# A change to a kernel

A Trainium2 kernel in raw Bass. Each change is traced through the code before it is run; then its result is given, and at the end why.

## The inputs

The reference program's inputs, by name, type and shape:

~~~text
L0_attn_x: float32 [8, 512, 512]
L0_attn_w_attn: float32 [512, 1536]
L0_attn_b_attn: float32 [1536]
L0_attn_w_proj: float32 [512, 512]
L0_attn_b_proj: float32 [512]
L0_ffn_w_fc: float32 [2048, 512]
L0_ffn_w_proj: float32 [512, 2048]
~~~

## The kernel

This version passes the check below. Parts that the changes do not touch are left out, as marked.

~~~python
import numpy as np
from contextlib import ExitStack
import concourse.bass as bass
from concourse import mybir
BATCHES, T, E, HEADS = 8, 512, 512, 16
HD = E // HEADS
F = 4 * E
PARTS = 128
TB = T // PARTS
EC = E // PARTS
FC = F // PARTS
VW = 2 * HD + 1
# ... lines 13 to 23 left out
QK_AT = {1: (0, 0), 2: (0, 1), 3: (1, 0), 4: (1, 1), 7: (2, 0), 8: (2, 1), 11: (3, 0), 12: (3, 1)}
# ... lines 25 to 32 left out
PIECE_ORDER = tuple(MAGNITUDE_AT.values())
PAIR_AT = {0: 4, 2: 5, 4: 6, 6: 7}
PAIR2_AT = {h: PAIRS + h - 4 for h in range(4, 4 + PAIRS)}
STEP_MAX = {9: 0, 10: 1, 11: 2, 12: 3, 13: 4, 14: 5}
LATE_MAX = (6,)
EARLY = len(STEP_MAX) + len(LATE_MAX)
MAX_AT = {0: 7, 2: 8, 3: 9, 5: 10, 7: 11, 8: 12, 9: 13, 11: 14, 12: 15}
SHIFT_AT = 15
X_AT = {8: 0, 10: 1, 12: 2, 15: 3}
X_NORM_AT = 6
CONSTS = 13
def general_plan(prev, here, nxt, setup):
    uses = []
    for u in range(FC):
        uses += [("shift", 0)] if here and u == SHIFT_AT else []
        uses += [("up", u)] if prev else []
        uses += [("xT", X_AT[u])] if nxt and u in X_AT else []
    if nxt and not here:
# ... lines 51 to 59 stand in the diff
    return {name: k for k, name in enumerate(uses)}
N_FIRST = len(general_plan(False, False, True, False))
N_SETUP = len(general_plan(False, True, True, True))
N_USUAL = len(general_plan(True, True, True, False))
N_NO_NEXT = len(general_plan(True, True, False, False))
AFTER_O = N_USUAL - 1 - general_plan(True, True, True, False)["oT", 3]
# ... lines 66 to 80 stand in the diff
    if isinstance(j, int) and j == BATCHES:
        return N_FIRST + N_SETUP + N_USUAL * (BATCHES - 2) + N_NO_NEXT
    return N_USUAL * j + (N_FIRST + N_SETUP - N_USUAL)
def general_bank(j, k):
    at = general_base(j) if isinstance(j, int) else N_FIRST + N_SETUP
    return (at + k) % 3
assert N_USUAL % 3 == 0
def need(eng, semaphore, count):
    if not isinstance(count, int) or count > 0:
        eng.wait_ge(semaphore, count)
def build(nc, x, w_attn, b_attn, w_proj, b_proj, w_fc, w_down, rope, out):
    f32, f16, bf16 = mybir.dt.float32, mybir.dt.float16, mybir.dt.bfloat16
    ALU = mybir.AluOpType
    ACT = mybir.ActivationFunctionType
    AX = mybir.AxisListType
    HI, LO = 0, 1
    x_v = x.rearrange("(r p) e -> p r e", p=PARTS)
    out_v = out.rearrange("(r p) e -> r p e", p=PARTS)
    with ExitStack() as ctx:
        def sb(name, shape, dt):
            return ctx.enter_context(nc.sbuf_tensor(name, shape, dt))
        def sem(name):
            return ctx.enter_context(nc.semaphore(name))
        wa = sb("wa", [PARTS, 2, EC, 3 * E], f16)
        wp = sb("wp", [PARTS, 2, EC, E], f16)
        t1T = sb("t1T", [PARTS, EC, F], f16)
        t2T = sb("t2T", [PARTS, FC, E], f16)
        c_sum = sb("c_sum", [PARTS, E], f32)
        qk_bias = sb("qk_bias", [PARTS, 2 * EC], f32)
# ... lines 110 to 120 left out
        qk = sb("qk", [PARTS, 2, HEADS, T], f16)
        v_sb = sb("v_sb", [PARTS, TB, HEADS, VW], f16)
        qkn = sb("qkn", [PARTS, 2, 4, T], f16)
        hT = sb("hT", [PARTS, 2, FC, T], f16)
        xT = sb("xT", [PARTS, 2, EC, T], f16)
        x2T = sb("x2T", [PARTS, 2, EC, T], f16)
# ... lines 127 to 135 left out
        m_f = sb("m_f", [HEADS * TB, PARTS], f32)
        m_half = sb("m_half", [HEADS * TB, 2, PARTS], f16)
# ... lines 138 to 148 left out
        gs = sb("gs", [PARTS, 2 * EC], f32)
# ... lines 150 to 155 left out
        PIECES = EC
        len_piece = FC * E // PIECES
        stage = hT[:, :, :, :].rearrange("p a c t -> p (a c t)").bitcast(f32)
        wa_in = stage[:, 0:EC * 3 * E].rearrange("p (c n) -> p c n", c=EC)
        y_sb = stage[:, 0:2 * E].rearrange("p (r e) -> p r e", r=2)
        xres = stage[:, 2 * E:6 * E].rearrange("p (b e) -> p b e", b=TB)
        oT = hT[:, 1, 8:12, :].rearrange("p c t -> p (c t)").rearrange(
            "p (r a c t) -> p r a c t", r=2, a=2, c=EC)
# ... lines 164 to 172 left out
        x2T_junk = x2T[:, 0, :, :].rearrange("p c t -> p (c t)")
        score = [ctx.enter_context(nc.psum_tensor(f"score{i}", [PARTS, 512], f32)) for i in range(3)]
        gen = [ctx.enter_context(nc.psum_tensor(f"gen{i}", [PARTS, 512], f32)) for i in range(3)]
        pv = ctx.enter_context(nc.psum_tensor("pv", [PARTS, 512], f32))
        down = ctx.enter_context(nc.psum_tensor("down", [PARTS, 512], f32))
        SQ_STEPS = 3 * FC
        H_SUM, H_SQ = 264, 268
        x_in, xres_in = sem("x_in"), sem("xres_in")
        wv_in, wp_in, rope_in, rows_in = sem("wv_in"), sem("wp_in"), sem("rope_in"), sem("rows_in")
        wqk_in = [sem(f"wqk_in{c}") for c in range(EC)]
# ... lines 183 to 194 left out
        g_full, g_drained = sem("g_full"), sem("g_drained")
        s_full, s_drained = sem("s_full"), sem("s_drained")
# ... lines 197 to 231 left out
        def _(sp):
# ... lines 233 to 236 left out
            for c in range(EC):
# ... lines 238 to 252 left out
            sp.dma_start(qk[96:98, 1, :, :], t16[96:98, 0, :].unsqueeze(1).to_broadcast([2, HEADS, T])
                         ).then_inc(k_rows, 16)
            def iteration(j, prev, here, nxt, setup):
                G, g0 = general_plan(prev, here, nxt, setup), general_base(j)
                S, s0 = score_plan(here, nxt), score_base(j)
                if nxt and here:
                    row = TB * (j + 1) if isinstance(j, int) else sp.snap(TB * (j + 1))
                    need(sp, xn_ready, TB * (j + 1))
                    if not setup:
                        sp.wait_ge(g_full, g0 - AFTER_O)
# ... lines 263 to 270 left out
                if here:
                    sp.wait_ge(g_drained, g0 + G["shift", 0] + 1)
                    for half in (HI, LO):
# ... lines 274 to 277 left out
                def store(tb):
                    row = TB * (j - 1) + tb if isinstance(j, int) else sp.snap(TB * (j - 1) + tb)
# ... lines 280 to 282 left out
                def stack(g):
                    if here:
                        n = max(4 * g + 3, max(h for h, what in QK_AT.items() if what[0] == g) + 2)
                        sp.wait_ge(s_full, s0 + S["scores", n] + 3)
                    else:
                        sp.wait_ge(g_drained, g0 + G["qk", (g, 1)] + 1)
# ... lines 289 to 294 left out
                for g in range(4):
                    if g == 3 and here:
# ... lines 297 to 300 left out
                        row = TB * j if isinstance(j, int) else sp.snap(TB * j)
# ... lines 302 to 311 left out
        def _(pe):
            pe.wait_ge(consts, CONSTS)
            pe.wait_ge(ident_copy, 3)
            def bias_columns():
                pe.wait_ge(bias_step, 4)
                for i in range(2 * EC):
                    mm = nc.tensor.matmul(down[:, i:i + 1], b_r1[:, PARTS * i:PARTS * (i + 1)], ones32[0:1, 0:1],
                                          start=True, stop=True)
                mm.then_inc(bias_cols, 1)
# ... lines 321 to 326 left out
            def sign_turn(pair):
# ... lines 328 to 330 left out
                for k in range(2):
                    for c in range(EC):
                        at = E * k + PARTS * c
                        mm = nc.tensor.transpose(signs[:, at:at + PARTS], t16[:, k, PARTS * c:PARTS * (c + 1)],
                                                 ident16[:, :])
                mm.then_inc(sign_full, 1)
            def iteration(j, prev, here, nxt, setup):
                G, g0 = general_plan(prev, here, nxt, setup), general_base(j)
                S, s0 = score_plan(here, nxt), score_base(j)
                def claim(name, n):
                    k = G[name, n]
                    need(pe, g_drained, g0 + k - 2)
                    return gen[general_bank(j, k)]
                def drained(name, n):
                    pe.wait_ge(g_drained, g0 + G[name, n] + 1)
                def claim_score(use, i):
                    need(pe, s_drained, s0 + S[use] + i - 2)
                    return score[i]
                def turn(bank, block, n=EC):
# ... lines 350 to 358 stand in the diff
                    cols = slice(PARTS * u, PARTS * (u + 1))
                    products(bank, [(t1T[:, c, cols], x2T[:, half, c, :]) for c in range(EC) for half in (HI, LO)]
                             ).then_inc(g_full, 1)
                def hidden_sums(u):
                    drained("up", u)
                    for half in (HI, LO):
                        for tb in range(TB):
                            first, final = u == 0 and half == HI, u == FC - 1 and half == LO
                            mm = nc.tensor.matmul(pv[:, H_SUM + tb:H_SUM + tb + 1],
                                                  hT[:, half, u, PARTS * tb:PARTS * (tb + 1)], ones16[:, 0:1],
                                                  start=first and tb == 0, stop=final, skip_group_check=True)
                    if u == FC - 1:
                        mm.then_inc(hsum_full, 1)
                def square_sums():
                    pe.wait_ge(sq_step, SQ_STEPS * j if here else SQ_STEPS * (j - 1) + FC - 1)
                    for tb in range(TB):
                        mm = nc.tensor.matmul(pv[:, H_SQ + tb:H_SQ + tb + 1], acc[:, PARTS * tb:PARTS * (tb + 1)],
                                              ones32[:, 0:1], start=True, stop=True)
                    mm.then_inc(hsq_full, 1)
                def ffn_down(tb, part):
                    if part == 0:
                        need(pe, down_drained, TB * (j - 1) + tb)
                    for u in range(4 * part, 4 * part + 4):
                        for half in (HI, LO):
                            mm = nc.tensor.matmul(down[:, :], hT[:, half, u, PARTS * tb:PARTS * (tb + 1)], t2T[:, u, :],
# ... lines 384 to 394 stand in the diff
                            mm = nc.tensor.matmul(bank[:, at:at + n], qk[0:96, 0, u, PARTS * tb:PARTS * (tb + 1)],
# ... lines 396 to 402 stand in the diff
                                                qk[0:98, 0, h, t0:t1], start=start, stop=True, skip_group_check=True)
                    if h == 0:
                        pe.wait_ge(k_rows, 16)
                        pe.wait_ge(shift_rows, 32 * (j + 1))
                    bank = claim_score(("scores", h), 0)
                    nc.tensor.matmul(bank[:, :].rearrange("p (b t) -> p b t", b=TB), identb[:, :],
                                     mask_b[:, :].unsqueeze(1).to_broadcast([PARTS, TB, PARTS]),
                                     start=True, stop=False, skip_group_check=True)
                    for s in range(TB):
                        mm = part(bank, PARTS * s, s, PARTS * s, PARTS * (s + 1), False)
                    mm.then_inc(s_full, 1)
                    bank = claim_score(("scores", h), 1)
                    part(bank, 0, 0, PARTS, T, True)
                    part(bank, 384, 2, 3 * PARTS, T, False).then_inc(s_full, 1)
                    bank = claim_score(("scores", h), 2)
                    part(bank, 0, 1, 2 * PARTS, T, True).then_inc(s_full, 1)
                def weigh(h):
                    pe.wait_ge(s_drained, s0 + S["scores", h] + 3)
                    need(pe, pv_drained, HEADS * j + h)
                    if prev and here and h == SQUARES_AT:
                        square_sums()
                    for tb in range(TB):
                        for s in range(tb + 1):
                            for half in (HI, LO):
                                at = block_at(s, tb)
                                mm = nc.tensor.matmul(pv[:, VW * tb:VW * (tb + 1)],
                                                      probs[:, h % 2, half, at:at + PARTS], v_sb[:, s, h, :],
                                                      start=(s == 0 and half == HI), stop=(s == tb and half == LO))
                    mm.then_inc(pv_full, 1)
                def x_turn(tb):
                    pe.wait_ge(xn_ready, TB * (j + 1) + tb + 1)
                    bank = claim("xT", tb)
                    turn(bank, lambda c: xn[:, tb % 2, PARTS * c:PARTS * (c + 1)]).then_inc(g_full, 1)
                def values(tb):
                    if not here and tb == 0:
                        drained("xT", 3)
                    bank = claim("v", tb)
                    rows = slice(PARTS * tb, PARTS * (tb + 1))
                    cols = slice(2 * E, 3 * E)
# ... lines 442 to 458 stand in the diff
                    bank = claim("oT", tb)
                    turn(bank, lambda c: xo[:, tb, PARTS * c:PARTS * (c + 1)]).then_inc(g_full, 1)
                def project(tb):
                    if setup and tb == 0:
                        pe.wait_ge(w_ready, 3)
                    drained("oT", tb)
                    bank = claim("proj", tb)
                    products(bank, [(oT[:, tb % 2, a, c, :], wp[:, b, c, :]) for c in range(EC)
                                    for a, b in ((HI, HI), (HI, LO), (LO, HI))] + [(lift[:, :], p_bias[:, :])]
                             ).then_inc(g_full, 1)
                def x2_turn(tb):
                    pe.wait_ge(xn2_ready, TB * j + tb + 1)
                    bank = claim("x2T", tb)
                    turn(bank, lambda c: xn[:, tb % 2, PARTS * c:PARTS * (c + 1)]).then_inc(g_full, 1)
                for u in range(FC):
                    if here and u == SHIFT_AT:
                        pe.wait_ge(s_drained, s0 + S["max", HEADS - 1] + 3)
                        bank = claim("shift", 0)
                        nc.tensor.transpose(bank[:, 0:PARTS], mx[:, :], ident32[:, :]).then_inc(g_full, 1)
                    if prev:
                        if u == 0:
                            pe.wait_ge(g_drained, g0)
# ... lines 481 to 483 left out
                    if here and u in MAX_AT:
                        max_pass(MAX_AT[u])
# ... lines 486 to 489 left out
                if prev:
                    ffn_down(0, 0)
                    ffn_down(0, 1)
                    hidden_sums(FC - 2)
                    hidden_sums(FC - 1)
                if here:
                    scores(0)
                if prev:
                    ffn_down(0, 2)
                    ffn_down(0, 3)
                    if not here:
                        square_sums()
                if nxt and not here:
                    pe.wait_ge(w_low, 2)
                    for tb in range(TB):
# ... lines 505 to 524 stand in the diff
                        elif nxt:
                            values(0)
                        if setup and h == 2:
                            gamma_total(1)
# ... lines 529 to 534 stand in the diff
                    for u in range(EARLY):
                        max_pass(u, 1)
                        if u % 2 == 0:
# ... lines 538 to 544 stand in the diff
                    o_turn(2)
                    project(1)
                    o_turn(3)
                    project(2)
                    project(3)
                    if setup:
                        pe.wait_ge(sign_drained, 2 * PAIRS)
                        for u in range(FC):
                            mm = nc.tensor.matmul(down[:, :], ones16[:, :], t2T[:, u, :], start=(u == 0),
# ... lines 554 to 568 stand in the diff
            def high(out, in_, bias=None, scale=1.0):
                if bias is None:
                    return nc.scalar.activation(out, in_, ACT.Copy, scale=scale)
                return nc.scalar.activation(out, in_, ACT.Identity, bias=bias, scale=scale)
            def iteration(j, prev, here, nxt, setup):
                G, g0 = general_plan(prev, here, nxt, setup), general_base(j)
                S, s0 = score_plan(here, nxt), score_base(j)
                def filled(name, n):
                    k = G[name, n]
                    act.wait_ge(g_full, g0 + k + 1)
                    return gen[general_bank(j, k)]
                def blocks(bank, n=PARTS):
                    return bank[:, :].rearrange("p (c t) -> p c t", t=n)
                def hidden(u):
                    bank = filled("up", u)
                    nc.scalar.activation(hT[:, HI, u, :], bank[:, :], ACT.Gelu, scale=gam[:, 0:1])
# ... lines 585 to 595 left out
                def x_turned(tb):
                    high(xT[:, HI, :, PARTS * tb:PARTS * (tb + 1)], blocks(filled("xT", tb))).then_inc(xT_hi, 1)
                def values(tb):
                    bank = filled("v", tb)
                    if here and tb == 0:
                        act.wait_ge(pv_full, HEADS * (j + 1))
                    high(v_sb[:, tb, :, 0:HD], blocks(bank, HD)).then_inc(v_hi, 1)
                def queries_keys(g, which):
                    bank = filled("qk", (g, which))
                    if not here and (g, which) == (0, 0):
                        act.wait_ge(w_ready, 2)
                    if which == 0:
                        need(act, stacked[(g - 2) % 4], 192 * (j + 1 + (1 if g >= 2 else 0)))
                    high(qkn[:, g % 2, 1 + which, :], bank[:, :], bias=qk_bias[:, EC * which + g:EC * which + g + 1]
                         ).then_inc(qk_hi, 1)
                def exponents(h):
                    for i, n in enumerate(SCORE_W):
                        act.wait_ge(s_full, s0 + S["scores", h] + i + 1)
                        nc.scalar.activation(probs[:, h % 2, HI, 512 * i:512 * i + n], score[i][:, 0:n], ACT.Exp,
                                             scale=1.0 / S_UP)
                        nc.scalar.activation(score[i][:, 0:n], score[i][:, 0:n], ACT.Exp, scale=1.0 / S_UP
# ... lines 617 to 621 left out
                def o_turned(tb):
                    high(oT[:, tb % 2, HI, :, :], blocks(filled("oT", tb))).then_inc(oT_hi, 1)
                def copy_y(tb):
                    bank = filled("proj", tb)
# ... lines 626 to 639 left out
                def x2_turned(tb):
                    high(x2T[:, HI, :, PARTS * tb:PARTS * (tb + 1)], blocks(filled("x2T", tb))).then_inc(x2T_hi, 1)
# ... lines 642 to 649 left out
                def sign_turned(pair):
                    act.wait_ge(sign_full, pair + 1)
                    if pair < PAIRS:
                        at = 2 * PARTS * pair
                        dst = t1T[:, :, at:at + 2 * PARTS].rearrange("p c (k t) -> p k c t", k=2)
                        src = signs.rearrange("p (k c t) -> p k c t", k=2, c=EC)
# ... lines 656 to 662 left out
                for u in range(FC):
# ... lines 664 to 673 left out
                    if nxt and u in X_AT:
                        if X_AT[u] == 0:
                            if not here:
                                act.wait_ge(wv_in, 16)
                                high(wa[:, HI, :, 2 * E:3 * E], wa_in[:, :, 2 * E:3 * E], scale=W_UP
# ... lines 679 to 684 left out
                if nxt and not here:
                    for c in range(EC):
                        act.wait_ge(rot_done, c + 1)
                        high(wa[:, HI, c, 0:2 * E], rot1[:, c % 2, :], scale=W_UP).then_inc(wqk_hi, 1)
                        values(c)
                for h in range(HEADS):
                    if nxt and h in QK_AT:
                        queries_keys(*QK_AT[h])
                    if nxt and not here:
                        if h == 3:
                            act.wait_ge(wp_in, 16)
                            high(wp[:, HI, :, :], x1[:, :, :], scale=W_UP).then_inc(wp_hi, 1)
                        if h in MAGNITUDE_AT:
                            magnitudes(0, wfc_in, MAGNITUDE_AT[h])
                    if here and h + 1 < HEADS:
                        exponents(h + 1)
                    if setup and h == 0:
                        magnitudes(1, wdown_in, PIECES - 1)
                    if setup and h in PAIR2_AT:
                        sign_turned(PAIR2_AT[h])
                    if prev and h in FINISH_AT:
                        final(FINISH_AT[h])
                if nxt and not here:
                    for pair in range(PAIRS_BEFORE):
                        sign_turned(pair)
                if prev and not here:
                    final(3)
# ... lines 712 to 718 stand in the diff
                    if prev:
                        final(3)
                    o_turned(2)
                    copy_y(1)
                    residual(0)
                    o_turned(3)
                    copy_y(2)
                    residual(1)
                    copy_y(3)
# ... lines 728 to 741 stand in the diff
            run(act, iteration)
        @block.vector
        def _(dve):
            V = nc.vector
            def low(out, whole, hi):
                return V.tensor_tensor(out, whole, hi, ALU.subtract)
            dve.wait_ge(consts, CONSTS)
            V.tensor_copy(ident16[:, :], ident32[:, :]).then_inc(ident_copy, 1)
            V.tensor_copy(identb[:, :], ident32[:, :]).then_inc(ident_copy, 1)
            V.tensor_copy(mask_b[:, :], m_stage).then_inc(ident_copy, 1)
            def rotation(c):
                cos2 = rope_sb[:, 0:E].unsqueeze(1).to_broadcast([PARTS, 2, E])
                dve.wait_ge(wqk_in[c], 16)
                if c >= 2:
                    dve.wait_ge(w_low, 2 + c - 1)
                V.tensor_tensor(rot1[:, c % 2, :].rearrange("p (a e) -> p a e", a=2),
                                wa_in[:, c, 0:2 * E].rearrange("p (a e) -> p a e", a=2), cos2, ALU.mult
                                ).then_inc(rot_step, 1)
            def rotated_low(c):
                dve.wait_ge(wqk_hi, c + 1)
                V.scalar_tensor_tensor(out=wa[:, LO, c, 0:2 * E], in0=rot1[:, c % 2, :], scalar=W_UP,
                                       in1=wa[:, HI, c, 0:2 * E], op0=ALU.mult, op1=ALU.subtract).then_inc(w_low, 1)
            def value_weights():
                dve.wait_ge(wv_hi, 1)
                for c in range(EC):
                    last_op = V.scalar_tensor_tensor(out=wa[:, LO, c, 2 * E:3 * E], in0=wa_in[:, c, 2 * E:3 * E],
                                                     scalar=W_UP, in1=wa[:, HI, c, 2 * E:3 * E],
# ... lines 769 to 780 left out
            def biases():
                dve.wait_ge(bias_step, 3)
                dve.wait_ge(rot_cross, 2 * EC + 2)
                V.tensor_tensor(b_r1, b_r1, b_r2, ALU.add).then_inc(bias_step, 1)
            def bias_ready():
                dve.wait_ge(bias_cols, 1)
                V.tensor_scalar(qk_bias[:, :], down[:, 0:2 * EC], W_UP, None, ALU.mult).then_inc(w_ready, 1)
            def projection_weights():
                dve.wait_ge(wp_hi, 1)
                for c in range(EC):
                    last_op = V.scalar_tensor_tensor(out=wp[:, LO, c, :], in0=x1[:, c, :], scalar=W_UP,
                                                     in1=wp[:, HI, c, :], op0=ALU.mult, op1=ALU.subtract)
                last_op.then_inc(w_ready, 1)
            def iteration(j, prev, here, nxt, setup):
                G, g0 = general_plan(prev, here, nxt, setup), general_base(j)
                S, s0 = score_plan(here, nxt), score_base(j)
                def bank_of(name, n):
                    return gen[general_bank(j, G[name, n])]
# ... lines 799 to 804 left out
                def thresholds(m):
                    s0 = 1 + 5 * m
# ... lines 807 to 809 left out
                    dve.wait_ge(g_step, s0 + 1)
# ... lines 811 to 814 left out
                    V.tensor_tensor(g_sq[:, m:m + 1], gam[:, m:m + 1], gam[:, m:m + 1], ALU.mult).then_inc(g_step, 1)
                    dve.wait_ge(g_step, s0 + 4)
                    if m == 1:
                        V.reciprocal(g_sq[:, 0:1], g_sq[:, 1:2]).then_inc(g_step, 1)
                        dve.wait_ge(g_step, s0 + 5)
                        V.tensor_scalar(c_fin[:, :], g_sq[:, 0:1], EPS_LN, None, ALU.mult).then_inc(g_step, 1)
                        dve.wait_ge(g_step, s0 + 6)
                def ternary(pair):
                    for k in range(2):
                        m, u = divmod(2 * pair + k, FC)
                        dve.wait_ge(tern_half, 2 * pair + k + 1)
                        if pair and k == 0:
                            dve.wait_ge(sign_full, pair)
                        V.scalar_tensor_tensor(out=t16[:, k, :], in0=stage[:, E * u:E * (u + 1)],
                                               scalar=theta[:, m, 0:1], in1=below[:, k, :], op0=ALU.is_gt,
                                               op1=ALU.subtract).then_inc(tern_ready, 1)
# ... lines 831 to 848 stand in the diff
                    V.tensor_scalar(m_f[:, :], bank[0:HEADS * TB, 0:PARTS], -1.0 / ROW_UP, P_LIFT * S_UP / ROW_UP,
                                    ALU.mult, ALU.add).then_inc(m_neg, 1)
                    dve.wait_ge(m_neg, j + 1)
                    V.tensor_copy(m_half[:, HI, :], m_f[:, :]).then_inc(m_hi, 1)
                    dve.wait_ge(m_hi, j + 1)
                    low(m_half[:, LO, :], m_f[:, :], m_half[:, HI, :]).then_inc(g_drained, 1)
                def moments(ln, tb):
                    V.tensor_scalar(negm[:, ln, tb:tb + 1], bn[:, ln, tb, 1:2], bn[:, ln, tb, 4:5], -0.5,
                                    ALU.add, ALU.mult)
                    V.bn_aggr(mv[:, ln, tb, :], bn[:, ln, tb, :]).then_inc(mv_done[ln], 1)
                def terms(ln, tbs, *var_ops):
                    V.tensor_scalar(veps[:, ln, tbs], mv[:, ln, tbs, 1], *var_ops).then_inc(ln_terms[ln], 1)
                def x_moments(tb):
                    if tb == 0:
                        dve.wait_ge(x_in, 16 * (j + 2))
                    V.bn_stats(bn[:, LX, tb, :], xo[:, tb, :]).then_inc(bn_done[LX], 1)
                    dve.wait_ge(bn_done[LX], TB * (j + 1) + tb + 1)
                    moments(LX, tb)
                    if tb == TB - 1:
                        dve.wait_ge(mv_done[LX], TB * (j + 2))
                        terms(LX, slice(0, TB), EPS_LN, None, ALU.add)
# ... lines 870 to 876 left out
                def hidden_variance():
                    if here:
                        dve.wait_ge(pv_full, HEADS * j + SQUARES_AT + 1)
# ... lines 880 to 904 left out
                def x_low(tb):
                    dve.wait_ge(xT_hi, TB * (j + 1) + tb + 1)
                    cols = slice(PARTS * tb, PARTS * (tb + 1))
                    low(xT[:, LO, :, cols], blocks(bank_of("xT", tb)), xT[:, HI, :, cols]).then_inc(g_drained, 1)
                def v_low(tb):
                    dve.wait_ge(v_hi, TB * (j + 1) + tb + 1)
                    low(v_sb[:, tb, :, HD + 1:VW], blocks(bank_of("v", tb), HD), v_sb[:, tb, :, 0:HD]
                        ).then_inc(g_drained, 1)
                def qk_low(g, which):
                    dve.wait_ge(qk_hi, 8 * (j + 1) + 2 * g + which + 1)
                    V.scalar_tensor_tensor(out=qkn[:, g % 2, 3 * which, :], in0=bank_of("qk", (g, which))[:, :],
                                           scalar=qk_bias[:, EC * which + g:EC * which + g + 1],
                                           in1=qkn[:, g % 2, 1 + which, :], op0=ALU.add, op1=ALU.subtract
                                           ).then_inc(g_drained, 1)
                def probs_low(h):
                    for i, n in enumerate(SCORE_W):
                        dve.wait_ge(exp_full, 48 * j + 3 * h + i + 1)
                        at = 512 * i
                        low(probs[:, h % 2, LO, at:at + n], score[i][:, 0:n], probs[:, h % 2, HI, at:at + n]
                            ).then_inc(s_drained, 1)
                def head_output(h):
                    n = HEADS * j + h
# ... lines 927 to 929 left out
                    pairs = bass.AP(pv, 0, [[512, PARTS], [VW, TB], [1, HD], [HD + 1, 2]])
                    V.tensor_reduce(oA[:, :, :], pairs, AX.X, ALU.add).then_inc(pv_drained, 1)
# ... lines 932 to 938 left out
                def o_low(tb):
                    dve.wait_ge(oT_hi, TB * j + tb + 1)
                    low(oT[:, tb % 2, LO, :, :], blocks(bank_of("oT", tb)), oT[:, tb % 2, HI, :, :]
                        ).then_inc(g_drained, 1)
                def y_moments(tb):
                    n = TB * j + tb
                    dve.wait_ge(y_copied, n + 1)
                    V.bn_stats(bn[:, LP, tb, :], bank_of("proj", tb)[:, :]).then_inc(g_drained, 1)
                    dve.wait_ge(g_drained, g0 + G["proj", tb] + 1)
                    moments(LP, tb)
                    dve.wait_ge(mv_done[LP], n + 1)
                    terms(LP, slice(tb, tb + 1), EPS_LN / PROJ_K ** 2, None, ALU.add)
                def first_sum(tb):
# ... lines 952 to 960 left out
                    terms(L1, slice(tb, tb + 1), 1.0 + EPS_BIT, EPS_LN * EPS_BIT, ALU.mult, ALU.add)
                def x2_low(tb):
                    dve.wait_ge(x2T_hi, TB * j + tb + 1)
                    cols = slice(PARTS * tb, PARTS * (tb + 1))
                    low(x2T[:, LO, :, cols], blocks(bank_of("x2T", tb)), x2T[:, HI, :, cols]).then_inc(g_drained, 1)
                for u in range(FC):
                    if setup and u in PAIR_AT:
                        ternary(PAIR_AT[u])
                    if here and u in MAX_AT:
                        maxima(MAX_AT[u])
# ... lines 971 to 991 left out
                if nxt and not here:
                    value_weights()
                    for c in range(EC):
                        dve.wait_ge(rot_step, c + 1)
                        dve.wait_ge(rot_cross, 2 * c + 2)
                        V.tensor_tensor(rot1[:, c % 2, :], rot1[:, c % 2, :], rot2[:, c % 2, :], ALU.add
                                        ).then_inc(rot_done, 1)
                        if c >= 1:
                            rotated_low(c - 1)
                            if c + 1 < EC:
                                rotation(c + 1)
                            v_low(c - 1)
                    rotated_low(EC - 1)
                    biases()
                    v_low(TB - 1)
                    bias_ready()
# ... lines 1008 to 1015 stand in the diff
                        qk_low(*QK_AT[h])
                    if nxt and not here and h == 3:
                        projection_weights()
                    if prev and here and h == SQUARES_AT:
                        hidden_variance()
                        final_terms(0)
                    if here:
# ... lines 1023 to 1028 stand in the diff
                    if setup and h == 2:
                        thresholds(1)
                    if setup and h + 1 in PAIR2_AT:
                        ternary(PAIR2_AT[h + 1])
                if nxt and not here:
                    thresholds(0)
                    dve.wait_ge(k_rows, 16)
                    for u in range(EARLY):
                        if u % 2 == 0:
                            ternary(u // 2)
                        maxima(u, 1)
                if prev and not here:
                    final(3)
                    final_terms(3)
# ... lines 1043 to 1049 stand in the diff
                        final(3)
                        final_terms(3)
                    y_moments(0)
                    o_low(2)
                    y_moments(1)
                    o_low(3)
                    first_sum(0)
                    y_moments(2)
                    first_sum(1)
# ... lines 1059 to 1074 stand in the diff
            run(dve, iteration)
        @block.gpsimd
        def _(pool):
            P = nc.gpsimd
            n_const = [0]
            def const(op):
                op.then_inc(consts, 1)
                n_const[0] += 1
            const(P.memset(ident32[:, :], 0.0))
            const(P.memset(mask_rows[:, :], 0.0))
            const(P.memset(m_stage, 0.0))
            const(P.memset(ones16[:, :], 1.0))
            const(P.memset(ones32[:, :], 1.0))
            const(P.memset(lift[:, :], BIAS_UP))
            const(P.memset(mhalf[:, :], -0.5))
            const(P.memset(mx[:, :], 0.0))
# ... lines 1091 to 1108 left out
            def crossed_weights():
                pool.wait_ge(rope_in, 16)
                for c in range(EC):
# ... lines 1112 to 1117 left out
            def iteration(j, prev, here, nxt, setup):
                G, g0 = general_plan(prev, here, nxt, setup), general_base(j)
                S, s0 = score_plan(here, nxt), score_base(j)
# ... lines 1121 to 1128 left out
                def power1(ln, b, tb):
                    n = TB * b + tb + 1
                    power(ln, slice(tb, tb + 1), n, n)
                def squares(u):
# ... lines 1133 to 1139 left out
                    pool.wait_ge(g_drained, g0 + G["up", u] + 1)
# ... lines 1141 to 1144 left out
                    P.tensor_tensor(whole[:, :], hT[:, HI, u, :], hT[:, LO, u, :], ALU.add).then_inc(sq_step, 1)
# ... lines 1146 to 1162 left out
                for u in range(FC):
# ... lines 1164 to 1168 left out
                    if nxt and u == (5 if setup else 2):
                        power(LX, slice(0, TB), j + 2, j + 2)
# ... lines 1171 to 1191 left out
def rope_table():
    freqs = (np.float32(THETA) ** (-(np.arange(0, HD, 2, dtype=np.float32) / np.float32(HD)))).astype(np.float32)
    angle = np.outer(np.arange(HEADS, dtype=np.float32), freqs).astype(np.float32)
# ... lines 1195 to 1216 left out
~~~

## The check

Each version is built for the chip and then run in the instruction-level simulator with its race detector on. The run must end, and the outputs must be finite and agree with the reference within bounds. A version can fail by a data race, a semaphore race, a deadlock, NaN or inf, wrong values, a read of memory that it has not written, or a refusal by the build. The simulator fills memory that was never written with NaN and refuses most reads of bytes that still belong to an earlier tile.

## Change 1, to the kernel above

~~~diff
--- before.py
+++ after.py
@@ -51,9 +51,10 @@
         uses += [("v", tb) for tb in range(TB)]
     for h in range(HEADS):
         uses += [("qk", QK_AT[h])] if nxt and h in QK_AT else []
+        uses += [("next max", 3 * STEP_MAX[h] + i) for i in range(3)] if here and nxt and h in STEP_MAX else []
     if here:
-        for name, n in (("v", 0), ("v", 1), ("oT", 0), ("oT", 1), ("proj", 0), ("oT", 2), ("proj", 1),
-                        ("oT", 3), ("proj", 2), ("proj", 3), ("v", 2), ("x2T", 0), ("v", 3), ("x2T", 1),
+        for name, n in (("v", 0), ("oT", 0), ("oT", 1), ("proj", 0), ("oT", 2), ("proj", 1), ("oT", 3),
+                        ("proj", 2), ("proj", 3), ("v", 1), ("x2T", 0), ("v", 2), ("x2T", 1), ("v", 3),
                         ("x2T", 2), ("x2T", 3)):
             if name != "v" or nxt:
                 uses.append((name, n))
@@ -66,15 +67,13 @@
 def score_plan(here, nxt):
     uses = [("max", h) for h in range(EARLY, HEADS)] + [("scores", 0)] if here else []
     for h in range(HEADS):
-        if nxt and here and h in STEP_MAX:
-            uses.append(("next max", STEP_MAX[h]))
         if here and h + 1 < HEADS:
             uses.append(("scores", h + 1))
     if nxt:
         uses += [("next max", h) for h in (LATE_MAX if here else range(EARLY))]
     return {use: 3 * k for k, use in enumerate(uses)}
 def score_base(j):
-    return 0 if isinstance(j, int) and j < 0 else 6 * HEADS * j + 3 * EARLY
+    return 0 if isinstance(j, int) and j < 0 else 3 * EARLY + 3 * (2 * HEADS - len(STEP_MAX)) * j
 def general_base(j):
     if isinstance(j, int) and j <= 0:
         return 0 if j < 0 else N_FIRST
@@ -350,9 +349,9 @@
                     for c in range(n):
                         mm = nc.tensor.transpose(bank[:, PARTS * c:PARTS * (c + 1)], block(c), ident32[:, :])
                     return mm
-                def products(bank, pairs, part=slice(None)):
-                    for n in range(len(pairs))[part]:
-                        mm = nc.tensor.matmul(bank[:, :], *pairs[n], start=(n == 0), stop=(n == len(pairs) - 1))
+                def products(bank, pairs):
+                    for n, (a, b) in enumerate(pairs):
+                        mm = nc.tensor.matmul(bank[:, :], a, b, start=(n == 0), stop=(n == len(pairs) - 1))
                     return mm
                 def up(u):
                     bank = claim("up", u)
@@ -384,11 +383,14 @@
                                                   start=(u == 0 and half == HI), stop=(u == FC - 1 and half == LO))
                     if part == 3:
                         mm.then_inc(down_full, 1)
-                def max_pass(u, ahead=0):
+                def max_pass(u, ahead=0, in_general=False):
                     if u % 4 == 0:
                         pe.wait_ge(stacked[u // 4], 192 * (j + ahead + 1))
                     for i, tbs in enumerate(((3,), (0, 2), (1,))):
-                        bank = claim_score(("next max" if ahead else "max", u), i)
+                        if in_general:
+                            bank = claim("next max", 3 * u + i)
+                        else:
+                            bank = claim_score(("next max" if ahead else "max", u), i)
                         at = 0
                         for tb in tbs:
                             n = PARTS * (tb + 1)
@@ -396,7 +398,7 @@
                                                   qk[0:96, 1, u, 0:n], start=(at == 0), stop=True,
                                                   skip_group_check=True)
                             at += n
-                        mm.then_inc(s_full, 1)
+                        mm.then_inc(g_full if in_general else s_full, 1)
                 def scores(h):
                     def part(bank, at, s, t0, t1, start):
                         return nc.tensor.matmul(bank[:, at:at + t1 - t0], qk[0:98, 1, h, PARTS * s:PARTS * (s + 1)],
@@ -442,17 +444,13 @@
                     products(bank, [(xT[:, a, c, rows], wa[:, b, c, cols]) for c in range(EC)
                                     for a, b in ((HI, HI), (HI, LO), (LO, HI))] + [(lift[:, :], v_bias[:, :])]
                              ).then_inc(g_full, 1)
-                def queries_keys(g, which, next_max=None):
+                def queries_keys(g, which):
                     if (g, which) == (0, 0) and here:
                         drained("xT", 3)
                     bank = claim("qk", (g, which))
                     cols = slice(E * which + PARTS * g, E * which + PARTS * (g + 1))
-                    pairs = [(wa[:, a, c, cols], xT[:, b, c, :]) for c in range(EC)
-                             for a, b in ((HI, HI), (HI, LO), (LO, HI))]
-                    products(bank, pairs, slice(0, len(pairs) // 2))
-                    if next_max is not None:
-                        max_pass(next_max, 1)
-                    products(bank, pairs, slice(len(pairs) // 2, None)).then_inc(g_full, 1)
+                    products(bank, [(wa[:, a, c, cols], xT[:, b, c, :]) for c in range(EC)
+                                    for a, b in ((HI, HI), (HI, LO), (LO, HI))]).then_inc(g_full, 1)
                 def o_turn(tb):
                     if tb == 0:
                         pe.wait_ge(o_ready, HEADS * (j + 1))
@@ -505,20 +503,16 @@
                         values(tb)
                     pe.wait_ge(w_low, 2 + EC)
                 for h in range(HEADS):
-                    next_max = STEP_MAX.get(h) if here and nxt else None
                     if nxt and h in QK_AT:
-                        queries_keys(*QK_AT[h], next_max)
+                        queries_keys(*QK_AT[h])
                         if not here and QK_AT[h] == (0, 0):
                             bias_columns()
                         if not here and QK_AT[h] == (3, 1):
                             gamma_total(0)
                     pieces = DOWN_AT.get(h, ()) if prev else ()
-                    if h and pieces:
-                        ffn_down(*pieces[0])
-                    if next_max is not None and h not in QK_AT:
-                        max_pass(next_max, 1)
-                    for tb, part in pieces[1:]:
-                        ffn_down(tb, part)
+                    if h:
+                        for tb, part in pieces:
+                            ffn_down(tb, part)
                     if here:
                         if h + 1 < HEADS:
                             scores(h + 1)
@@ -529,6 +523,8 @@
                         if setup and h in PAIR2_AT:
                             sign_turn(PAIR2_AT[h])
                         weigh(h)
+                        if nxt and h in STEP_MAX:
+                            max_pass(STEP_MAX[h], 1, in_general=True)
                     if h == 0 and pieces:
                         ffn_down(*pieces[0])
                 if nxt and not here:
@@ -538,7 +534,7 @@
                             sign_turn(u // 2)
                 if here:
                     if nxt:
-                        values(1)
+                        max_pass(LATE_MAX[0], 1)
                     o_turn(0)
                     o_turn(1)
                     project(0)
@@ -554,15 +550,15 @@
                                                   stop=(u == FC - 1))
                         mm.then_inc(c_full, 1)
                     if nxt:
-                        values(2)
+                        values(1)
                     x2_turn(0)
                     if nxt:
+                        values(2)
+                    x2_turn(1)
+                    if nxt:
                         values(3)
-                    x2_turn(1)
                     x2_turn(2)
                     x2_turn(3)
-                    if nxt:
-                        max_pass(LATE_MAX[0], 1)
             run(pe, iteration)
         @block.scalar
         def _(act):
@@ -712,7 +708,6 @@
                 if here:
                     if nxt:
                         values(0)
-                        values(1)
                     o_turned(0)
                     o_turned(1)
                     copy_y(0)
@@ -728,14 +723,16 @@
                     residual(2)
                     normalise2(0)
                     if nxt:
-                        values(2)
+                        values(1)
                     residual(3)
                     normalise2(1)
                     x2_turned(0)
                     if nxt:
-                        values(3)
+                        values(2)
                     normalise2(2)
                     x2_turned(1)
+                    if nxt:
+                        values(3)
                     normalise2(3)
                     x2_turned(2)
                     x2_turned(3)
@@ -831,18 +828,22 @@
                 def hidden_low(u):
                     dve.wait_ge(h_full, FC * (j - 1) + u + 1)
                     low(hT[:, LO, u, :], bank_of("up", u)[:, :], hT[:, HI, u, :]).then_inc(g_drained, 1)
-                def maxima(u, ahead=0):
-                    dve.wait_ge(s_full, s0 + S["next max" if ahead else "max", u] + 3)
+                def maxima(u, ahead=0, in_general=False):
+                    if in_general:
+                        dve.wait_ge(g_full, g0 + G["next max", 3 * u + 2] + 1)
+                    else:
+                        dve.wait_ge(s_full, s0 + S["next max" if ahead else "max", u] + 3)
                     V.tensor_copy(spare[:, :], mhalf[:, 0:1])
                     for i, tbs in enumerate(((3,), (0, 2), (1,))):
+                        bank = bank_of("next max", 3 * u + i) if in_general else score[i]
                         at = 0
                         for tb in tbs:
                             n = PARTS * (tb + 1)
-                            part = score[i][:, at:at + n]
+                            part = bank[:, at:at + n]
                             op = V.tensor_tensor_reduce(part, part, mask_rows[:, T - n:T], 1.0, -3.0e38, ALU.add,
                                                         ALU.max, mx[:, TB * u + tb:TB * u + tb + 1])
                             at += n
-                        op.then_inc(s_drained, 1)
+                        op.then_inc(g_drained if in_general else s_drained, 1)
                 def halve_maxima():
                     bank = bank_of("shift", 0)
                     dve.wait_ge(g_full, g0 + G["shift", 0] + 1)
@@ -1008,8 +1009,6 @@
                 for h in range(HEADS):
                     if setup and h == 2:
                         magnitude(1)
-                    if here and nxt and h in STEP_MAX:
-                        maxima(STEP_MAX[h], 1)
                     if nxt and h in QK_AT:
                         if not here and QK_AT[h] == (3, 1):
                             magnitude(0)
@@ -1023,6 +1022,8 @@
                         head_output(h)
                         if h + 1 < HEADS:
                             probs_low(h + 1)
+                        if nxt and h in STEP_MAX:
+                            maxima(STEP_MAX[h], 1, in_general=True)
                     if prev and h in FINAL_AT:
                         final(FINAL_AT[h])
                         final_terms(FINAL_AT[h])
@@ -1043,7 +1044,7 @@
                 if here:
                     if nxt:
                         v_low(0)
-                        v_low(1)
+                        maxima(LATE_MAX[0], 1)
                     o_low(0)
                     o_low(1)
                     if prev:
@@ -1059,16 +1060,16 @@
                     y_moments(3)
                     first_sum(2)
                     if nxt:
-                        v_low(2)
+                        v_low(1)
                     first_sum(3)
                     x2_low(0)
                     if nxt:
+                        v_low(2)
+                    x2_low(1)
+                    if nxt:
                         v_low(3)
-                    x2_low(1)
                     x2_low(2)
                     x2_low(3)
-                    if nxt:
-                        maxima(LATE_MAX[0], 1)
                 if setup:
                     dve.wait_ge(c_full, 1)
                     V.tensor_copy(c_sum[:, :], down[:, :]).then_inc(c_ready, 1)
~~~

### Trace

1. The diff, in order.
- `general_plan`: adds 3 "next max" uses after the qk use at each h in `STEP_MAX`. The tail is reordered so v1, v2, v3 come later.
- `score_plan` loses the six step maxima, and `score_base` gets a new slope.
- PE: `products` loses `part`; `max_pass` gains `in_general` (gen banks, `g_full`).
- PE: `queries_keys` is unsplit, the ffn pieces are looped under `if h:`, and the step `max_pass` moves after `weigh(h)`.
- PE tail: the late max replaces `values(1)`, and v1..v3 move.
- ACT tail: v1..v3 move.
- DVE: `maxima` gains `in_general` (`bank_of`, `g_drained`) and moves after `probs_low(h + 1)`. The tail is reordered the same way.

2. Plan sizes. A usual iteration has 16 up, 1 shift, 4 xT, 8 qk, 18 next max and 16 in the tail, which is 63. `assert N_USUAL % 3 == 0` holds. N_FIRST = 4+4+8 = 16, N_SETUP = 63-16 = 47, N_NO_NEXT = 16+1+12 = 29. Bases: j=0 is 16; j=1 is 63; symbolic j gives 63j+(16+47-63) = 63j; j=7 is 441; j=8 is 16+47+378+29 = 470 = 441+29. The symbolic bank uses (63+k)%3, equal to (63j+k)%3. The counts are continuous.

3. Score sizes. Nine maxima (7..15), 16 scores and one late max are 26 uses, 78 counts. `3 * EARLY + 3 * (2 * HEADS - len(STEP_MAX)) * j` is 21+78j. The first iteration (j=-1, base 0) makes 7 uses, 21 counts. j=0 starts at 21, j=1 at 99. They agree.

4. Does PE issue gen uses in plan order? At h=9: `scores(10)`, `weigh(9)`, `max_pass(0, 1, in_general=True)`, keys 0,1,2. At h=11: qk (3,0), then the maxima for 2, keys 6..8. At h=14: keys 15..17. At h=15 `values(0)` claims v0. The tail runs oT0, oT1, proj0, oT2, proj1, oT3, proj2, proj3, v1, x2T0, v2, x2T1, v3, x2T2, x2T3. This equals the new tuple.

5. Does DVE drain in that order? In the loop, `qk_low` comes first and `maxima` last. The tail is v_low0, late maxima (score banks), o_low0, o_low1, y0, o_low2, y1, o_low3, y2, y3, v_low1, x2_low0, v_low2, x2_low1, v_low3, x2_low2, x2_low3. It is equal, so counting `g_drained` identifies the right use.

6. ACT waits by name. Its order is v0, oT0, oT1, y0, oT2, y1, oT3, y2, y3, v1, x2T0, v2, x2T1, v3, x2T2, x2T3, monotone with the plan. Is `xn[:, tb % 2]` still safe? `normalise2(2)` still follows `x2_turned(0)`, whose `filled` waits for that transpose, and `normalise2(3)` follows `x2_turned(1)`. That order survives.

7. Gen bank reuse. For a step max with first index k, `claim` waits `g0 + k - 2`, so use k-3, the bank's previous tenant, is drained. The three claims need k-3, k-2 and k-1 drained, none of them its own triple. DVE waits `g0 + G["next max", 3 * u + 2] + 1`, all three filled, then drains each bank after its last reduce. ACT does not touch these banks; for qk tenants `qk_low` waits `qk_hi` first. The Trainium skill's PSUM page makes two engines in one bank × quadrant at once an error; the full/drained pair separates them here.

8. Accumulation in a borrowed bank. For i=1, tb 0 writes columns 0..127 with start, then tb 2 writes 128..511 without it. The PSUM page says the starting matmul clears the bank's bits, so the second overwrites. Widths of 512, 512 and 256 fit a [128,512] fp32 bank. VectorE may read and write PSUM in fp32, so the operands are legal.

9. Can the loop lock? At h=10: PE issues `scores(11)`, whose claims need `probs_low(10)`, done by DVE in step 9. `weigh(10)` needs scores(10) drained, the same. `max_pass` needs earlier gen uses, drained in step 9. DVE step 10: `head_output(10)` needs `weigh(10)`; `probs_low(11)` needs ACT's exponents of scores(11); `maxima` needs the max pass. At h=11 qk(3,0) needs only the first use of step 10's triple drained. At h=15 v0 needs key 15 drained, done in DVE step 14. No cycle appears.

10. Next-batch qk data. u=0 waits `stacked[0]` at 192(j+2) at h=9, u=4 waits `stacked[1]` at h=13, and u=6 follows it on PE. `stack(0)` waits scores(4), `stack(1)` scores(7), both issued well before. Does `s_full` of scores(4) still show that `qk_low(0,1)` ended? Its third claim needs scores(3) drained, done in DVE step 2 after `qk_low` of step 2. For g=3, scores(15) implies `probs_low(14)` in step 13, after the qk of step 12. For g=1 and g=2, scores(7) and scores(11) imply steps 5 and 9. Removing maxima from the score plan does not break this.

11. Late max. PE issues it after `weigh(15)`; its claims need scores(15) drained, done in DVE step 14. DVE reaches it after `v_low(0)`, which needs ACT v0, which waits `pv_full` of `weigh(15)`, issued before `max_pass`. It closes. The next iteration's max 7 claims follow in the score plan.

12. mx. Step maxima write columns 4u..4u+3 of the next batch. The current shift transpose read mx earlier, and `halve_maxima` on DVE waited for its `g_full`. The next shift waits for max 15's `s_drained`, a later DVE write; the skill's tensor page calls the VectorE queue strict FIFO.

13. The ffn pieces under `if h:`. Would h=0 lose `pieces[1:]`? `DOWN_AT` is left out. In the passing code those would run before `pieces[0]`, the first of tb 1, whose start would wipe them; so h=0 has one piece. For h>0 the order is unchanged, with no max pass between.

14. v_sb and xT. ACT's `values(0)` still waits `pv_full`, and the later v's follow it. Next weights wait on score drains after `v_low(3)` on DVE. xT is rewritten by ACT only after its `values(3)` wait. `AFTER_O` is 9 uses after oT3, the same in the setup tail, so SP's wait still names oT3.

15. Setup. `ternary(PAIR2_AT[h + 1])` follows `maxima` on DVE; of the sign turns, the PE's max pass at h needs those up to `sign_turn(h)`, fed by DVE step h-1. No cycle. Waits in unprinted SP and Pool lines cannot be checked; the printed ones go by name.

16. Forecast: no fault is found. The riskiest new access is the step maximum written into a gen bank between qk uses. It is closed by `need(pe, g_drained, g0 + k - 2)` with identical plan, PE and DVE orders. The version should pass.

Verdict before the run: it passes the check (chance of passing: 91 in 100).

### Result

The version passed the check.

## Why change 1 passed

A near version deadlocked:

~~~text
DeadlockException: Deadlock detected!
simulate(): machine quiescent with 65 timeline(s) still parked — deadlock:
  core 0 I-10567: parked on SemWait { wait: SyncWait { sync_type: semaphore, id: 149, ant_name: Some("g_drained"), wait_mode: sem_ge_imm, wait_value: Some(64), wait_reg: None }, receive_overhead_ns: 35 }
  core 0 I-1794: parked on SemWait { wait: SyncWait { sync_type: semaphore, id: 151, ant_name: Some("s_drained"), wait_mode: sem_ge_imm, wait_value: Some(115), wait_reg: None }, receive_overhead_ns: 29 }
[cut]
~~~

From that version to this one:

~~~diff
--- before.py
+++ after.py
@@ -74,5 +74,5 @@
     return {use: 3 * k for k, use in enumerate(uses)}
 def score_base(j):
-    return 0 if isinstance(j, int) and j < 0 else 6 * HEADS * j + 3 * EARLY
+    return 0 if isinstance(j, int) and j < 0 else 3 * EARLY + 3 * (2 * HEADS - len(STEP_MAX)) * j
 def general_base(j):
     if isinstance(j, int) and j <= 0:
~~~

The step maxima moved from the score banks to the gen banks, so each iteration from j = 0 to j = 6 now makes 9 + 16 + 1 = 26 score uses, or 78 counts. The first iteration makes 7 uses, 21 counts. `score_base` must follow: `3 * EARLY + 3 * (2 * HEADS - len(STEP_MAX)) * j` gives 21, 99, 177.

The near version kept `6 * HEADS * j + 3 * EARLY`, which also gives 21 at j = 0 but 117 at j = 1. `s_drained` stands at 99 when the batch j = 0 is done. The first claim of max 7 at j = 1, `need(pe, s_drained, s0 + S[use] + i - 2)`, then waits for 117 + 0 + 0 - 2 = 115, which is the printed value. With the new base it waits for 97.

The other wait, `g_drained` at 64, is 63 + 0 + 1, the drain of up 0 at j = 1. It is likely Pool's `pool.wait_ge(g_drained, g0 + G["up", u] + 1)`. DVE calls `maxima(7)` first at u = 0 and waits for `s_full` at 120, so `hidden_low(0)` likely never runs.

The rule comes from the code: a base that an iteration's waits use must equal the counts that the plans before it make. The gen side holds likewise: 63 uses, and identical plan, PE and DVE orders. The chip was not run.

The trace in hindsight. Step 3 decided it: 21 counts, then 78 per iteration, so bases 21 and 99. Steps 2, 4, 5 and 7 close the gen side: 63 uses, `g0 + k - 2`, one order on both engines. Step 6 rests on the left-out body of `normalise2`, step 13 on the left-out `DOWN_AT`, and step 15 leaves unprinted SP and Pool waits open. The pass settles these for the simulator only, since the run ended with right values and no race was reported.

To carry over. When uses move from one counted pool of banks to another, recount each plan and check that each base equals the sum of all earlier plans at j = 1 as well, because j = 0 can agree by accident.
